# Expert-row store of the mixture-of-experts layer: the indirect scatter into the DRAM row buffer now uses an add

A Trainium2 kernel in raw Bass, reviewed for correctness before it was run.

## The reference

~~~python
import numpy as np
import jax
import jax.numpy as jnp
def _softmax(x, axis=-1):
    return jax.nn.softmax(x, axis=axis)
def _gelu(x):
    return jax.nn.gelu(x, approximate=True)
def _silu(x):
    return jax.nn.silu(x)
def _sigmoid(x):
    return jax.nn.sigmoid(x)
def _layernorm(x, axis=-1, eps=1e-05):
    m = jnp.mean(x, axis=axis, keepdims=True)
    v = jnp.var(x, axis=axis, keepdims=True)
    return (x - m) / jnp.sqrt(v + eps)
def _scatter_add(tgt, idx, src, axis=0):
    return tgt.at[idx].add(src)
def _segment_sum(src, seg, n):
    return jax.ops.segment_sum(src, seg, n)
kernel_name = 'mk_prb_d2_jaxref_r8_96c548'
def setup_inputs(seed: int=0):
    np.random.seed(seed)
    _w = jnp.asarray
    def _L0_attn_setup():
        import jax, jax.numpy as jnp
        import numpy as np
        from jax import lax
        B_SZ, L, D_INNER, D_STATE, DT_RANK = (2, 256, 256, 16, 64)
        key = jax.random.key(seed)
        k = jax.random.split(key, 6)
        x = jax.random.normal(k[0], (B_SZ, L, D_INNER), dtype=jnp.float32)
        A = jnp.tile(jnp.arange(1, D_STATE + 1, dtype=jnp.float32)[None, :], (D_INNER, 1))
        A_log = jnp.log(A)
        D = jnp.ones((D_INNER,), dtype=jnp.float32)
        dt_init_std = DT_RANK ** (-0.5)
        W_x = jax.random.normal(k[1], (DT_RANK + 2 * D_STATE, D_INNER), dtype=jnp.float32) * D_INNER ** (-0.5)
        W_dt = jax.random.uniform(k[2], (D_INNER, DT_RANK), dtype=jnp.float32, minval=-dt_init_std, maxval=dt_init_std)
        dt = jnp.exp(jax.random.uniform(k[3], (D_INNER,), dtype=jnp.float32) * (np.log(0.1) - np.log(0.001)) + np.log(0.001))
        dt = jnp.clip(dt, 0.001, None)
        b_dt = dt + jnp.log(-jnp.expm1(-dt))
        return {'x': x, 'A_log': A_log, 'D': D, 'W_x': W_x, 'W_dt': W_dt, 'b_dt': b_dt}
    _L0_attn_in = _L0_attn_setup()
    def _L0_ffn_setup():
        import jax, jax.numpy as jnp
        import numpy as np
        B, S, D, H = (4, 256, 256, 1024)
        def fwht(x):
            orig_shape = x.shape
            n = orig_shape[-1]
            x = x.reshape(-1, n)
            h = 1
            while h < n:
                xb = x.reshape(-1, n // (2 * h), 2, h)
                a = xb[:, :, 0, :]
                b = xb[:, :, 1, :]
                x = jnp.stack([a + b, a - b], axis=2).reshape(-1, n)
                h *= 2
            scale = jnp.asarray(1.0 / np.sqrt(n), dtype=x.dtype)
            return (x * scale).reshape(orig_shape)
        key = jax.random.key(seed)
        kx, k1, k2, k3 = jax.random.split(key, 4)
        x = jax.random.normal(kx, (B, S, D), dtype=jnp.float32)
        W1 = jax.random.normal(k1, (H, D), dtype=jnp.float32) * (1.0 / np.sqrt(D))
        W2 = jax.random.normal(k2, (D, H), dtype=jnp.float32) * (1.0 / np.sqrt(H))
        W3 = jax.random.normal(k3, (H, D), dtype=jnp.float32) * (1.0 / np.sqrt(D))
        return {'x': x, 'W1': W1, 'W2': W2, 'W3': W3}
    _L0_ffn_in = _L0_ffn_setup()
    def _L1_attn_setup():
        import jax, jax.numpy as jnp
        import numpy as np
        EMBED_DIM = 256
        NUM_HEADS = 16
        HEAD_DIM = EMBED_DIM // NUM_HEADS
        D_K = 128
        SCALE = 1.0 / float(np.sqrt(HEAD_DIM))
        LAYER_DEPTH = 6 / 12
        BATCH, SEQ = (2, 256)
        key = jax.random.key(seed)
        ks = jax.random.split(key, 8)
        return {'hidden_states': jax.random.normal(ks[0], (BATCH, SEQ, EMBED_DIM), jnp.float32), 'c_attn_w': jax.random.normal(ks[1], (EMBED_DIM, 3 * EMBED_DIM), jnp.float32) * 0.02, 'c_attn_b': jax.random.normal(ks[2], (3 * EMBED_DIM,), jnp.float32) * 0.02, 'c_proj_w': jax.random.normal(ks[3], (EMBED_DIM, EMBED_DIM), jnp.float32) * 0.02, 'c_proj_b': jax.random.normal(ks[4], (EMBED_DIM,), jnp.float32) * 0.02, 'cam_gate': jax.random.normal(ks[5], (D_K,), jnp.float32) * 0.1, 'cam_w0': jax.random.normal(ks[6], (1,), jnp.float32), 'cam_w1': jax.random.normal(ks[7], (1,), jnp.float32)}
    _L1_attn_in = _L1_attn_setup()
    def _L1_ffn_setup():
        import jax, jax.numpy as jnp
        import numpy as np
        B, S, D = (4, 128, 256)
        H = 512
        NE = 8
        TOPK = 2
        key = jax.random.key(seed)
        ks = jax.random.split(key, 9)
        s = lambda fan_in: 1.0 / np.sqrt(fan_in)
        return {'x': jax.random.normal(ks[0], (B, S, D), dtype=jnp.float32), 'W1': jax.random.normal(ks[1], (NE, D, H), dtype=jnp.float32) * s(D), 'b1': jnp.zeros((NE, H), dtype=jnp.float32), 'W2': jax.random.normal(ks[2], (NE, H, H), dtype=jnp.float32) * s(H), 'b2': jnp.zeros((NE, H), dtype=jnp.float32), 'W3': jax.random.normal(ks[3], (NE, H, D), dtype=jnp.float32) * s(H), 'b3': jnp.zeros((NE, D), dtype=jnp.float32), 'Wg': jax.random.normal(ks[4], (D, NE), dtype=jnp.float32) * s(D), 'bg': jnp.zeros((NE,), dtype=jnp.float32)}
    _L1_ffn_in = _L1_ffn_setup()
    _d = {'L0_attn_x': _L0_attn_in['x'], 'L0_attn_A_log': _L0_attn_in['A_log'], 'L0_attn_D': _L0_attn_in['D'], 'L0_attn_W_x': _L0_attn_in['W_x'], 'L0_attn_W_dt': _L0_attn_in['W_dt'], 'L0_attn_b_dt': _L0_attn_in['b_dt'], 'L0_ffn_W1': _L0_ffn_in['W1'], 'L0_ffn_W2': _L0_ffn_in['W2'], 'L0_ffn_W3': _L0_ffn_in['W3'], 'L1_attn_c_attn_w': _L1_attn_in['c_attn_w'], 'L1_attn_c_attn_b': _L1_attn_in['c_attn_b'], 'L1_attn_c_proj_w': _L1_attn_in['c_proj_w'], 'L1_attn_c_proj_b': _L1_attn_in['c_proj_b'], 'L1_attn_cam_gate': _L1_attn_in['cam_gate'], 'L1_attn_cam_w0': _L1_attn_in['cam_w0'], 'L1_attn_cam_w1': _L1_attn_in['cam_w1'], 'L1_ffn_W1': _L1_ffn_in['W1'], 'L1_ffn_b1': _L1_ffn_in['b1'], 'L1_ffn_W2': _L1_ffn_in['W2'], 'L1_ffn_b2': _L1_ffn_in['b2'], 'L1_ffn_W3': _L1_ffn_in['W3'], 'L1_ffn_b3': _L1_ffn_in['b3'], 'L1_ffn_Wg': _L1_ffn_in['Wg'], 'L1_ffn_bg': _L1_ffn_in['bg']}
    _x0 = _d['L0_attn_x']
    _d['L0_attn_x'] = jax.random.normal(jax.random.fold_in(jax.random.key(seed), 1), (4, 256, 256), dtype=_x0.dtype)
    del _x0
    return _d
def reference(L0_attn_x, L0_attn_A_log, L0_attn_D, L0_attn_W_x, L0_attn_W_dt, L0_attn_b_dt, L0_ffn_W1, L0_ffn_W2, L0_ffn_W3, L1_attn_c_attn_w, L1_attn_c_attn_b, L1_attn_c_proj_w, L1_attn_c_proj_b, L1_attn_cam_gate, L1_attn_cam_w0, L1_attn_cam_w1, L1_ffn_W1, L1_ffn_b1, L1_ffn_W2, L1_ffn_b2, L1_ffn_W3, L1_ffn_b3, L1_ffn_Wg, L1_ffn_bg):
    def _L0_attn_ref(x, A_log, D, W_x, W_dt, b_dt):
        import jax, jax.numpy as jnp
        import numpy as np
        from jax import lax
        B_SZ, L, D_INNER, D_STATE, DT_RANK = (2, 256, 256, 16, 64)
        A = -jnp.exp(A_log)
        xp = jnp.einsum('bld,pd->blp', x, W_x)
        delta_p = xp[..., :DT_RANK]
        B_proj = xp[..., DT_RANK:DT_RANK + D_STATE]
        C_proj = xp[..., DT_RANK + D_STATE:]
        delta = jax.nn.softplus(jnp.einsum('blr,dr->bld', delta_p, W_dt) + b_dt)
        A_bar = jnp.exp(jnp.einsum('bld,dn->bldn', delta, A))
        Bx = jnp.einsum('bld,bln->bldn', delta, B_proj) * x[..., None]
        def step(h, inp):
            Ab_t, bx_t, c_t = inp
            h = Ab_t * h + bx_t
            y_t = jnp.einsum('bdn,bn->bd', h, c_t)
            return (h, y_t)
        h0 = jnp.zeros((x.shape[0], D_INNER, D_STATE), dtype=x.dtype)
        _, ys = lax.scan(step, h0, (A_bar.transpose(1, 0, 2, 3), Bx.transpose(1, 0, 2, 3), C_proj.transpose(1, 0, 2)))
        y = ys.transpose(1, 0, 2)
        return y + x * D
    def _L0_ffn_ref(x, W1, W2, W3):
        import jax, jax.numpy as jnp
        import numpy as np
        B, S, D, H = (4, 256, 256, 1024)
        def fwht(x):
            orig_shape = x.shape
            n = orig_shape[-1]
            x = x.reshape(-1, n)
            h = 1
            while h < n:
                xb = x.reshape(-1, n // (2 * h), 2, h)
                a = xb[:, :, 0, :]
                b = xb[:, :, 1, :]
                x = jnp.stack([a + b, a - b], axis=2).reshape(-1, n)
                h *= 2
            scale = jnp.asarray(1.0 / np.sqrt(n), dtype=x.dtype)
            return (x * scale).reshape(orig_shape)
        up_gate = jnp.einsum('bsd,hd->bsh', x, W1)
        up_lin = jnp.einsum('bsd,hd->bsh', x, W3)
        hidden = jax.nn.silu(up_gate) * up_lin
        hidden = fwht(hidden)
        out = jnp.einsum('bsh,dh->bsd', hidden, W2)
        return out
    def _L1_attn_ref(hidden_states, c_attn_w, c_attn_b, c_proj_w, c_proj_b, cam_gate, cam_w0, cam_w1):
        import jax, jax.numpy as jnp
        import numpy as np
        EMBED_DIM = 256
        NUM_HEADS = 16
        HEAD_DIM = EMBED_DIM // NUM_HEADS
        D_K = 128
        SCALE = 1.0 / float(np.sqrt(HEAD_DIM))
        LAYER_DEPTH = 6 / 12
        BATCH, SEQ = (2, 256)
        qkv = hidden_states @ c_attn_w + c_attn_b
        Q, K, V = jnp.split(qkv, 3, axis=2)
        attn_scores = jnp.einsum('bse,bte->bst', Q, K) * SCALE
        Q_cam, K_cam, V_cam = (Q[:, :, :D_K], K[:, :, :D_K], V[:, :, :D_K])
        base_A = jax.lax.stop_gradient(jax.nn.softmax(jnp.einsum('bsd,btd->bst', Q_cam, K_cam) * SCALE, axis=-1))
        layer_weight = jax.nn.sigmoid(cam_w0[0] + cam_w1[0] * LAYER_DEPTH)
        cam_ctx = jnp.einsum('bst,btd->bsd', base_A, V_cam)
        cam_bias = jnp.einsum('bsd,btd->bst', jnp.tanh(cam_ctx * cam_gate), K_cam)
        cam_bias = cam_bias * (SCALE * layer_weight)
        final_attn = jax.nn.softmax(attn_scores + cam_bias, axis=-1)
        context = jnp.einsum('bst,bte->bse', final_attn, V)
        output = context @ c_proj_w + c_proj_b
        return output
    def _L1_ffn_ref(x, W1, b1, W2, b2, W3, b3, Wg, bg):
        import jax, jax.numpy as jnp
        import numpy as np
        B, S, D = (4, 128, 256)
        H = 512
        NE = 8
        TOPK = 2
        gate_logits = jnp.einsum('bsd,dn->bsn', x, Wg) + bg
        gate_weights = jax.nn.softmax(gate_logits, axis=-1)
        topv, topi = jax.lax.top_k(gate_weights, TOPK)
        h = jax.nn.gelu(jnp.einsum('bsd,ndh->nbsh', x, W1) + b1[:, None, None, :], approximate=False)
        h = jax.nn.gelu(jnp.einsum('nbsh,nhf->nbsf', h, W2) + b2[:, None, None, :], approximate=False)
        eo = jnp.einsum('nbsf,nfd->nbsd', h, W3) + b3[:, None, None, :]
        comb = jnp.sum(jax.nn.one_hot(topi, NE, dtype=x.dtype) * topv[..., None], axis=-2)
        out = jnp.einsum('nbsd,bsn->bsd', eo, comb)
        return out
    x = L0_attn_x
    xn = _layernorm(x, axis=-1)
    x = x + _L0_attn_ref(xn, L0_attn_A_log, L0_attn_D, L0_attn_W_x, L0_attn_W_dt, L0_attn_b_dt) + _L0_ffn_ref(xn, L0_ffn_W1, L0_ffn_W2, L0_ffn_W3)
    xn = _layernorm(x, axis=-1)
    x = x + _L1_attn_ref(xn, L1_attn_c_attn_w, L1_attn_c_attn_b, L1_attn_c_proj_w, L1_attn_c_proj_b, L1_attn_cam_gate, L1_attn_cam_w0, L1_attn_cam_w1) + _L1_ffn_ref(xn, L1_ffn_W1, L1_ffn_b1, L1_ffn_W2, L1_ffn_b2, L1_ffn_W3, L1_ffn_b3, L1_ffn_Wg, L1_ffn_bg)
    return x
_drawn_inputs = setup_inputs
def setup_inputs(seed=0):
    import zlib
    import numpy as np
    out = dict(_drawn_inputs(seed))
    spreads = {'L0_attn_D': (1.0, 0.2),
     'L1_ffn_b1': (0.0, 2.0),
     'L1_ffn_b2': (0.0, 1.835),
     'L1_ffn_b3': (0.0, 1.218),
     'L1_ffn_bg': (0.0, 1.144)}
    factors = {'L1_attn_c_attn_w': 8.0,
     'L1_attn_c_attn_b': 8.0,
     'L1_attn_c_proj_w': 8.0,
     'L1_attn_c_proj_b': 19.167,
     'L1_attn_cam_gate': 8.0}
    for name, (base, spread) in spreads.items():
        noise = np.random.default_rng([zlib.crc32(name.encode()), seed]).standard_normal(out[name].shape)
        drawn = base * np.exp(spread * noise) if base else spread * noise
        out[name] = jnp.asarray(drawn.astype(out[name].dtype))
    for name, factor in factors.items():
        out[name] = (out[name] * factor).astype(out[name].dtype)
    return out
~~~

## The kernel before

This version passed the check below.

Parts that the change does not touch are left out, as marked.

~~~python
from contextlib import ExitStack
import concourse.bass as bass
from concourse import mybir
F32 = mybir.dt.float32
BF16 = mybir.dt.bfloat16
I32 = mybir.dt.int32
U32 = mybir.dt.uint32
ALU = mybir.AluOpType
ACT = mybir.ActivationFunctionType
AX = mybir.AxisListType
P = 128
BATCH, SEQ, D = 4, 256, 256
TOK = BATCH * SEQ
NT = TOK // P
DH = D // P
NS, RANK = 16, 64
H0 = 1024
HC = H0 // P
QT_ = 4
QW = TOK // QT_
UNITS = NS * DH
UPQ = UNITS // QT_
NE, HM = 8, 512
KM = HM // P
MT = 2 * NT + NE - 1
BANK_OF_QK = (0, 1, 2, 3, 4, 5, 0, 1)
EPS = 1e-5
SCALE = 0.25
V_BDT, V_D, V_ALOG, V_QKB, V_GATE, V_W0, V_W1, V_B1, V_B2, V_WG, V_END = (
    0, 2, 4, 36, 40, 41, 42, 43, 75, 107, 123)
R_VB, R_PB, R_BG, R_END = 0, 256, 512, 520
C_ID, C_HAD, C_KEY, C_TILE, C_END = 0, 128, 256, 264, 264 + MT
B_TRI, B_ONE, B_END = 0, 128, 256
def build(nc, x, wx, wdt, w1, w3, w2, vecs, rows, consts, bconsts, sel, cattn, cproj,
          mw1, mw2, mw3, b3, zeros, home_of, no_home, out):
    assert UPQ == HC and UNITS == QT_ * UPQ
    with ExitStack() as ctx:
        def sb(name, shape, dt=F32):
            return ctx.enter_context(nc.sbuf_tensor(name, shape, dt))
        def sem(name):
            return ctx.enter_context(nc.semaphore(name))
# ... lines 42 to 119 left out
        raw2 = area_d[:, 1024:1536]
        yout = area_d[:, 1536:1792]
        h1T = area_e[:, 0:512].rearrange("p (k t) -> p k t", k=KM)
        h2T = area_e[:, 512:1024].rearrange("p (k t) -> p k t", k=KM)
        picked = [area_c[:].rearrange("p (t d) -> p t d", t=NT),
                  nrmT[:].rearrange("p k t -> p (k t)").rearrange("p (t d) -> p t d", t=NT)]
        xbuf = nc.dram_tensor("dispatched", (MT * P, D), F32, kind="Internal").ap()
        home_buf = nc.dram_tensor("homes", (P * MT, 1), I32, kind="Internal").ap()
        ybuf = nc.dram_tensor("expert_rows", (2 * TOK + MT * P, D), F32, kind="Internal").ap()
        psum = ctx.enter_context(nc.psum_tensor("psum", [P, 8, 512], F32))
        def bank(i, n=1):
            return psum[:, i:i + n, :].rearrange("p b n -> p (b n)")
        L = {n: sem(f"load_{n}") for n in ("x", "x2", "wx", "wdt", "w1", "w3", "w2", "vec", "row", "cst", "bcst", "sel",
                                           "cattn", "cproj", "zero", "mw1", "mw2", "mw1_late", "mw2_late", "mw3", "b3", "home", "no_home")}
        dve_chain, act_chain, pool_chain = sem("dve_chain"), sem("act_chain"), sem("pool_chain")
        out_done = sem("out_done")
        stats_done = sem("stats_done")
        var_ready, sqrt_ready, nrm_ready, nrmT_ready = (
            sem("var_ready"), sem("sqrt_ready"), sem("nrm_ready"), sem("nrmT_ready"))
        turned = sem("turned")
        fly_ready, had_ready, down_ready = sem("fly_ready"), sem("had_ready"), sem("down_ready")
        rank_ready, rank_copied, bc_ready, bc_done = sem("rank_ready"), sem("rank_copied"), sem("bc_ready"), sem("bc_done")
        z_ready, absexp_done, onepl_done, log_done, amat_ready, delta_ready, z_read = (
            sem("z_ready"), sem("absexp_done"), sem("onepl_done"), sem("log_done"), sem("amat_ready"),
            sem("delta_ready"), sem("z_read"))
        decay_zero, less_lost = sem("decay_zero"), sem("less_lost")
        b_ready, c_ready, decay_ready = sem("b_ready"), sem("c_ready"), sem("decay_ready")
        bx_done, scan_done, yc_done, y_added = sem("bx_done"), sem("scan_done"), sem("yc_done"), sem("y_added")
        up_ready, up_read, th_ready, prod_done, hid_ready, hid_used, acc_free = (
            sem("up_ready"), sem("up_read"), sem("th_ready"), sem("prod_done"), sem("hid_ready"), sem("hid_used"),
            sem("acc_free"))
        sumT_ready, late_sumT_ready, back_ready, x1_ready = sem("sumT_ready"), sem("late_sumT_ready"), sem("back_ready"), sem("x1_ready")
        z2_ready, lw_ready = sem("z2_ready"), sem("lw_ready")
        logits_ready, soft_in, soft_out, top2_ready, e2_ready, mask_ready, prefix_ready, slots_ready = (
            sem("logits_ready"), sem("soft_in"), sem("soft_out"), sem("top2_ready"), sem("e2_ready"),
            sem("mask_ready"), sem("prefix_ready"), sem("slots_ready"))
        owner_ready, comb_ready, combT_ready, combT_done = (
            sem("owner_ready"), sem("comb_ready"), sem("combT_ready"), sem("combT_done"))
        scattered, homes_scattered, homes_loaded, home_ready, home_read = sem("scattered"), sem("homes_scattered"), sem("homes_loaded"), sem("home_ready"), sem("home_read")
        bias_added, proj_added = sem("bias_added"), sem("proj_added")
        qk_ready, qk_done, v_ready, v_done = sem("qk_ready"), sem("qk_done"), sem("v_ready"), sem("v_done")
        scores_ready, bias_ready, exp_done, probs_ready, probsT_ready, probsT_done = (
            sem("scores_ready"), sem("bias_ready"), sem("exp_done"), sem("probs_ready"), sem("probsT_ready"),
            sem("probsT_done"))
        context_ready, tanh_done, query_done, ctx_done = (
            sem("context_ready"), sem("tanh_done"), sem("query_done"), sem("ctx_done"))
        x_loaded, x_turned, xT_ready, l1_ready, r1_ready, t1_ready, h1_ready = (
            sem("x_loaded"), sem("x_turned"), sem("xT_ready"), sem("l1_ready"), sem("r1_ready"), sem("t1_ready"),
            sem("h1_ready"))
        l2_ready, r2_ready, t2_ready, h2_ready, l3_ready, y_ready, y_stored = (
            sem("l2_ready"), sem("r2_ready"), sem("t2_ready"), sem("h2_ready"), sem("l3_ready"), sem("y_ready"),
            sem("y_stored"))
        picked_ready = [sem(f"picked_ready{g}") for g in range(NT // 2)]
        proj_ready, first_added, out_ready = sem("proj_ready"), sem("first_added"), sem("out_ready")
        block = ctx.enter_context(nc.Block())
        def attention_steps():
            return [[(s // 3, s % 3, b) for b in range(BATCH) for s in [d - b // 2] if 0 <= s < 6]
                    for d in range(BATCH // 2 + 5)]
        def nth(which, b):
            turns = sorted((3 * p + i // 2, i, p) for p in range(2) for i in range(BATCH))
            return turns.index((3 * which + b // 2, b, which)) + 1
        def n_of(q, c):
            return q * (UPQ // DH) + c // DH
        @block.sync
        def _(sp):
            x_t = x.rearrange("(t p) d -> p t d", p=P)
            sp.dma_start(res[:, 0:4, :], x_t[:, 0:4, :]).then_inc(L["x"], 16)
            sp.dma_start(res[:, 4:8, :], x_t[:, 4:8, :]).then_inc(L["x2"], 16)
            sp.dma_start(cst[:], consts).then_inc(L["cst"], 16)
            sp.dma_start(vec[:], vecs).then_inc(L["vec"], 16)
            sp.dma_start(wx_sb, wx.rearrange("(k p) m -> p k m", p=P)).then_inc(L["wx"], 16)
            sp.dma_start(wdt_sb, wdt).then_inc(L["wdt"], 16)
            sp.dma_start(gate_w, w1.rearrange("(k p) h -> p k h", p=P)).then_inc(L["w1"], 16)
            sp.dma_start(lin_w, w3.rearrange("(k p) h -> p k h", p=P)).then_inc(L["w3"], 16)
            sp.dma_start(bcst[:], bconsts.bitcast(BF16)).then_inc(L["bcst"], 16)
            sp.dma_start(row[:], rows).then_inc(L["row"], 16)
            sp.dma_start(cattn_sb[:, :, 0:3 * D], cattn.rearrange("(k p) n -> p k n", p=P)).then_inc(L["cattn"], 16)
            sp.dma_start(cproj_sb[:], cproj.rearrange("(k p) n -> p k n", p=P)).then_inc(L["cproj"], 16)
            e1 = mw1.rearrange("e (k p) n -> p e k n", p=P)
            e2_ = mw2.rearrange("e (k p) n -> p e k n", p=P)
            e3 = mw3.rearrange("e (k p) n -> p e k n", p=P)
            sp.dma_start(xbuf, zeros).then_inc(L["zero"], 16)
            sp.dma_start(home_buf, no_home).then_inc(L["no_home"], 16)
            sp.dma_start(home_sb[:], home_of).then_inc(L["home"], 16)
            for e in range(6):
                sp.dma_start(moe_w1[:, e], e1[:, e]).then_inc(L["mw1"], 16)
                sp.dma_start(moe_w2[:, e], e2_[:, e]).then_inc(L["mw2"], 16)
            sp.wait_ge(hid_used, UNITS + 2)
            sp.wait_ge(b_ready, UNITS)
            sp.wait_ge(c_ready, UNITS)
            for e in (6, 7):
                sp.dma_start(moe_w1[:, e], e1[:, e]).then_inc(L["mw1_late"], 16)
            for e in range(NE):
                sp.dma_start(moe_w3[:, e], e3[:, e]).then_inc(L["mw3"], 16)
            sp.wait_ge(sumT_ready, 2)
            sp.wait_ge(late_sumT_ready, 2)
            for e in (6, 7):
                sp.dma_start(moe_w2[:, e], e2_[:, e]).then_inc(L["mw2_late"], 16)
            sp.wait_ge(qk_ready, 8)
            sp.dma_start(b3_sb, b3).then_inc(L["b3"], 16)
            def load_x(m):
                sp.dma_start(xin, xbuf[bass.ds(m * P, P), :]).then_inc(x_loaded, 16)
            sp.wait_ge(scattered, 16 * 2 * NT)
            load_x(0)
            for m in (1, 2, 3):
                sp.wait_ge(x_turned, m)
                load_x(m)
            sp.wait_ge(homes_scattered, 16 * 2 * NT)
            sp.dma_start(homes[:], home_buf.rearrange("(p m) one -> p (m one)", p=P)).then_inc(homes_loaded, 16)
            with sp.Fori(1, MT - 3) as m:
                sp.wait_ge(x_turned, m + 3)
                load_x(m + 3)
            y_t = ybuf[0:2 * TOK].rearrange("(k t p) d -> p k t d", k=2, p=P)
            sp.wait_ge(y_stored, 16 * MT)
            for g in range(NT // 2):
                sp.dma_start(picked[0][:, 2 * g:2 * g + 2, :], y_t[:, 0, 2 * g:2 * g + 2, :]).then_inc(picked_ready[g], 16)
            out_t = out.rearrange("(t p) d -> p t d", p=P)
            for g in range(NT // 2):
                sp.wait_ge(out_ready, 2 * g + 2)
                sp.dma_start(out_t[:, 2 * g:2 * g + 2, :], res[:, 2 * g:2 * g + 2, :]).then_inc(out_done, 16)
            sp.wait_ge(out_done, 16 * (NT // 2))
        @block.gpsimd
        def _(pool):
            pool.dma_start(down_w.rearrange("p (c d) -> p c d", c=HC),
                           w2.rearrange("(c p) d -> p c d", p=P)).then_inc(L["w2"], 16)
            pool.dma_start(sel_w, sel.bitcast(BF16).rearrange("p (s m) -> p s m", m=P)).then_inc(L["sel"], 16)
            nc.gpsimd.memset(bc_split[96:128, :], 0.0).then_inc(hid_ready, 2)
            pool.wait_ge(hid_ready, 2)
            pool.wait_ge(L["w2"], 16)
            src, dst = down_w, fly
            done = 0
            for stage, half in enumerate((1, 2, 4)):
                a = src.rearrange("p (g two n) -> p g two n", two=2, n=half * D)
                o = dst.rearrange("p (g two n) -> p g two n", two=2, n=half * D)
                if stage:
                    pool.wait_ge(fly_ready, 2 * stage)
                nc.gpsimd.tensor_tensor(o[:, :, 0, :], a[:, :, 0, :], a[:, :, 1, :], ALU.add).then_inc(fly_ready, 1)
                nc.gpsimd.tensor_tensor(o[:, :, 1, :], a[:, :, 0, :], a[:, :, 1, :], ALU.subtract).then_inc(fly_ready, 1)
                src, dst = dst, src
            for k in range(DH):
                pool.wait_ge(z_read, 2 * k + 2)
                pool.wait_ge(onepl_done, k + 1)
                nc.gpsimd.tensor_tensor(delta[:, k, :], delta[:, k, :], area_g[:, TOK * k:TOK * k + TOK],
                                        ALU.subtract).then_inc(less_lost, 1)
            pool.wait_ge(nrmT_ready, 4)
            pool.wait_ge(L["vec"], 16)
            for k in range(DH):
                nc.gpsimd.tensor_scalar(yacc[:, k, :], nrmT[:, k, :], vec[:, V_D + k:V_D + k + 1], None,
                                        ALU.mult).then_inc(y_added, 1)
            def add_state(c):
                nc.gpsimd.tensor_tensor(yacc[:, c % 2, :], yacc[:, c % 2, :], state[:, c % 2, :],
                                        ALU.add).then_inc(y_added, 1)
            def unit(q, c, late=False, last=False):
                u = q * UPQ + c
                g = gl[c % 2]
                pool.wait_ge(th_ready, u + 1)
                nc.gpsimd.tensor_tensor(g[:, 0:QW], g[:, 0:QW], g[:, QW:2 * QW], ALU.mult).then_inc(prod_done, 1)
                pool.wait_ge(prod_done, u + 1)
                pool.wait_ge(hid_used, u + 1)
                nc.gpsimd.tensor_tensor(hid[c % 2], g[:, 0:QW], th[c % 2], ALU.mult).then_inc(hid_ready, 1)
                if late:
                    return
                n = u - last
                pool.wait_ge(yc_done, n + 1)
                pool.wait_ge(y_added, n + 1)
                add_state(c - last)
            with pool.Fori(0, QT_ - 1) as q:
                for c in range(UPQ):
                    unit(q, c)
            for c in range(UPQ):
                unit(QT_ - 1, c, late=(c == UPQ - 2), last=(c == UPQ - 1))
            pool.wait_ge(acc_free, QT_ + 1)
            pool.wait_ge(y_added, UNITS + 2)
            for g in (2, 3):
                t = slice(g * QW, g * QW + QW)
                nc.gpsimd.tensor_tensor(yacc[:, :, t], yacc[:, :, t], ffn_out[:, :, t], ALU.add).then_inc(late_sumT_ready, 1)
            pool.wait_ge(nrm_ready, 2 * NT)
            pool.wait_ge(L["row"], 16)
            nc.gpsimd.tensor_tensor(res[:], res[:], row[:, R_PB:R_PB + D].unsqueeze(1).to_broadcast([P, NT, D]),
                                    ALU.add).then_inc(bias_added, 1)
            def at(slots, k, t):
                return bass.IndirectOffsetOnAxis(ap=slots[:, k, t:t + 1], axis=0)
            pool.wait_ge(L["zero"], 16)
            pool.wait_ge(slots_ready, 1)
            for t in range(NT):
                for k in range(2):
                    pool.indirect_dma_start(out=xbuf, out_offset=at(slot, k, t), in_=nrm[:, t, :],
                                            in_offset=None).then_inc(scattered, 16)
            pool.wait_ge(slots_ready, 2)
            pool.wait_ge(L["no_home"], 16)
            pool.wait_ge(L["home"], 16)
            for t in range(NT):
                for k in range(2):
                    pool.indirect_dma_start(out=home_buf, out_offset=at(home_slot, k, t),
                                            in_=home_sb[:, k * NT + t:k * NT + t + 1],
                                            in_offset=None).then_inc(homes_scattered, 16)
            def store_y(m):
                nc.gpsimd.tensor_copy(home[:], homes[:, bass.ds(m, 1)]).then_inc(home_ready, 1)
                pool.wait_ge(home_ready, m + 1)
                pool.wait_ge(y_ready, m + 2)
                nc.gpsimd.tensor_tensor(home_seen[:], home[:], home[:], ALU.add).then_inc(home_read, 1)
                pool.indirect_dma_start(out=ybuf, out_offset=bass.IndirectOffsetOnAxis(ap=home[:, 0:1], axis=0),
                                        in_=yout, in_offset=None).then_inc(y_stored, 16)
            pool.wait_ge(homes_loaded, 16)
            store_y(0)
            with pool.Fori(1, MT) as m:
                pool.wait_ge(home_read, m)
                pool.wait_ge(y_stored, 16 * m)
                store_y(m)
        @block.scalar
        def _(act):
            act.wait_ge(var_ready, 1)
            nc.scalar.activation(ln_s[:], ln_v[:], ACT.Sqrt).then_inc(sqrt_ready, 1)
            act.wait_ge(L["vec"], 16)
            nc.scalar.activation(amat[:], vec[:, V_ALOG:V_ALOG + 2 * NS], ACT.Exp).then_inc(act_chain, 1)
            act.wait_ge(act_chain, 1)
            nc.scalar.mul(amat[:], amat[:], -1.0).then_inc(amat_ready, 1)
            for g in (0, 2):
                act.wait_ge(turned, g + 1)
                nc.scalar.copy(nrmT[:, g // 2, 0:512], bank(g)).then_inc(nrmT_ready, 1)
            act.wait_ge(rank_ready, 1)
            nc.scalar.copy(area_f[0:RANK, 0:TOK], bank(0, 2)[0:RANK, :]).then_inc(rank_copied, 1)
            for k in range(DH):
                z, e = bank(2 + 2 * k, 2), area_g[:, TOK * k:TOK * k + TOK]
                act.wait_ge(z_ready, k + 1)
                nc.scalar.activation(e, z, ACT.Abs, bias=vec[:, V_BDT + k:V_BDT + k + 1]).then_inc(z_read, 1)
                act.wait_ge(z_read, 2 * k + 1)
                nc.scalar.activation(e, e, ACT.Exp, scale=-1.0).then_inc(absexp_done, 1)
                nc.scalar.activation(delta[:, k, :], z, ACT.Relu, bias=vec[:, V_BDT + k:V_BDT + k + 1]).then_inc(z_read, 1)
            act.wait_ge(bc_ready, 1)
            act.wait_ge(hid_ready, 2)
            nc.scalar.copy(bc_split[0:96, :], bank(6, 2)[0:96, :]).then_inc(bc_done, 1)
            for k in range(DH):
                act.wait_ge(onepl_done, k + 1)
                nc.scalar.activation(loan2[:, TOK * k:TOK * k + TOK], loan2[:, TOK * k:TOK * k + TOK],
                                     ACT.Ln).then_inc(log_done, 1)
            act.wait_ge(z2_ready, 1)
            nc.scalar.activation(lw[:, 1:2], lw[:, 0:1], ACT.Tanh, scale=0.5).then_inc(lw_ready, 1)
            for g, b in enumerate((0, 1, 6, 7)):
                act.wait_ge(had_ready, g + 1)
                nc.scalar.mul(down_w[:, 512 * g:512 * g + 512], bank(b), 0.5 / H0 ** 0.5).then_inc(down_ready, 1)
            act.wait_ge(decay_zero, 1)
            act.wait_ge(delta_ready, 1)
            def decays(q, c):
                act.wait_ge(scan_done, q * UPQ + c + 1)
                nc.scalar.activation(decay[:, c % 2, :].rearrange("p (b t) -> p b t", b=BATCH)[:, :, 1:SEQ],
                                     delta[:, c % 2, :].rearrange("p (b t) -> p b t", b=BATCH)[:, :, 1:SEQ],
                                     ACT.Exp, scale=amat[:, bass.ds((c % DH) * NS + n_of(q, c), 1)]).then_inc(decay_ready, 1)
            def unit(q, c, last_quarter):
                u = q * UPQ + c
                if not (last_quarter and c == UPQ - 1):
                    decays(*((q, c + 1) if c + 1 < UPQ else (q + 1, 0)))
                act.wait_ge(up_ready, u + 1)
                act.wait_ge(hid_ready, u + 1)
                nc.scalar.copy(gl[c % 2], bank(6)).then_inc(up_read, 1)
                nc.scalar.activation(th[c % 2], bank(6)[:, 0:QW], ACT.Tanh, scale=0.5).then_inc(up_read, 1)
                act.wait_ge(up_read, 2 * u + 4)
                nc.scalar.add(th[c % 2], th[c % 2], 1.0).then_inc(th_ready, 1)
            def quarter(q, last_quarter):
                for c in range(UPQ):
                    unit(q, c, last_quarter)
                act.wait_ge(hid_used, q * UPQ + UPQ + 2)
                nc.scalar.copy(ffn_out[:, :, bass.ds(q * QW, QW)],
                               bank(7).rearrange("p (k t) -> p k t", k=DH)).then_inc(acc_free, 1)
            act.wait_ge(amat_ready, 1)
            decays(0, 0)
            with act.Fori(0, QT_ - 1) as q:
                quarter(q, False)
            quarter(QT_ - 1, True)
            act.wait_ge(var_ready, 2)
            nc.scalar.activation(ln_s[:], ln_v[:], ACT.Sqrt).then_inc(sqrt_ready, 1)
            for g in (0, 2):
                act.wait_ge(turned, 4 + g + 1)
                nc.scalar.copy(nrmT[:, g // 2, 0:512], bank(g)).then_inc(nrmT_ready, 1)
            def qk_out(g):
                m, t = g // 2, g % 2
                act.wait_ge(qk_ready, g + 1)
                dst = (qT, kT)[m // 2][:, m % 2, 512 * t:512 * t + 512]
                nc.scalar.activation(dst, bank(BANK_OF_QK[g]), ACT.Identity, bias=vec[:, V_QKB + m:V_QKB + m + 1]).then_inc(qk_done, 1)
            act.wait_ge(soft_in, 1)
            nc.scalar.activation(expd, logit, ACT.Exp).then_inc(soft_out, 1)
            for g in range(2):
                qk_out(g)
            act.wait_ge(top2_ready, 1)
            nc.scalar.activation(e2, top2, ACT.Exp).then_inc(e2_ready, 1)
            for g in range(2, 8):
                qk_out(g)
            act.wait_ge(combT_ready, 1)
            act.wait_ge(qk_ready, 8)
            nc.scalar.copy(combT, bank(4, 2)[0:NE, :]).then_inc(combT_done, 1)
            for steps in attention_steps():
                for which, step, b in steps:
                    a_bank, b_bank = (2 * b, 2 * b + 1) if which == 0 else (2 * b + 1, 2 * b)
                    if step == 0:
                        act.wait_ge(bias_ready, nth(which, b))
                        for i in range(2):
                            nc.scalar.activation(probs[:, b, i, :], bank(a_bank)[:, SEQ * i:SEQ * i + SEQ], ACT.Exp,
                                                 bias=smax[:, which, b, i:i + 1], scale=SCALE,
                                                 accum_out=ssum[:, which, b, i:i + 1]).then_inc(exp_done, 1)
                    if step == 1:
                        act.wait_ge(probsT_ready, nth(which, b))
                        nc.scalar.copy(probsT[:, b].rearrange("p k t -> p (k t)"), bank(b_bank)).then_inc(probsT_done, 1)
                    if step == 2 and which == 0:
                        act.wait_ge(context_ready, nth(0, b))
                        nc.scalar.activation(probs[:, b, 0, :], bank(a_bank)[:, 0:SEQ], ACT.Tanh,
                                             scale=vec[:, V_GATE:V_GATE + 1]).then_inc(tanh_done, 1)
                    if step == 2 and which == 1:
                        act.wait_ge(context_ready, nth(1, b))
                        act.wait_ge(slots_ready, 2)
                        act.wait_ge(combT_ready, 1)
                        nc.scalar.copy(ctxT[:, :, SEQ * b:SEQ * b + SEQ],
                                       bank(a_bank).rearrange("p (k t) -> p k t", k=DH)).then_inc(ctx_done, 1)
            def gelus(src, dst, bias_col, e, done):
                for k in range(KM):
                    last = nc.scalar.activation(dst[:, k, :], bank(src)[:, P * k:P * k + P], ACT.Gelu,
                                                bias=vec[:, bass.ds(bias_col + KM * e + k, 1)])
                last.then_inc(done, 1)
            def layer1_out(m, first_tile=False):
                e = act.value_load(owner[0:1, bass.ds(m, 1)], min_val=0, max_val=NE - 1)
                act.wait_ge(t1_ready, m + 1)
                if not first_tile:
                    act.wait_ge(l2_ready, m)
                gelus(2, h1T, V_B1, e, h1_ready)
            def layer2_out(m, first_tile=False):
                e = act.value_load(owner[0:1, bass.ds(m, 1)], min_val=0, max_val=NE - 1)
                act.wait_ge(t2_ready, m + 1)
                if not first_tile:
                    act.wait_ge(l3_ready, m)
                gelus(4, h2T, V_B2, e, h2_ready)
            act.wait_ge(owner_ready, 1)
            layer1_out(0, first_tile=True)
            layer1_out(1)
            layer2_out(0, first_tile=True)
            with act.Fori(1, MT - 1) as m:
                layer1_out(m + 1)
                layer2_out(m)
            layer2_out(MT - 1)
            y_t = ybuf[0:2 * TOK].rearrange("(k t p) d -> p k t d", k=2, p=P)
            act.wait_ge(y_stored, 16 * MT)
            for g in range(NT // 2):
                act.dma_start(picked[1][:, 2 * g:2 * g + 2, :], y_t[:, 1, 2 * g:2 * g + 2, :]).then_inc(picked_ready[g], 16)
        @block.tensor
        def _(pe):
            pe.wait_ge(L["cst"], 16)
            def turn_tiles(phase):
                for g in range(4):
                    k, th4 = g // 2, g % 2
                    for j in range(4):
                        t = 4 * th4 + j
                        if k == 0:
                            pe.wait_ge(nrm_ready, phase * NT + t + 1)
                        last = nc.tensor.transpose(bank(g)[:, P * j:P * j + P], nrm[:, t, P * k:P * k + P], ident)
                    last.then_inc(turned, 1)
            turn_tiles(0)
            pe.wait_ge(nrmT_ready, 4)
            pe.wait_ge(L["wx"], 16)
            def project_norm(cols, b, ready):
                m = cols.stop - cols.start
                for t in range(2):
                    for k in range(DH):
                        last = nc.tensor.matmul(bank(b + t)[0:m, :], wx_sb[:, k, cols], nrmT[:, k, 512 * t:512 * t + 512],
                                                start=(k == 0), stop=(k == DH - 1))
                last.then_inc(ready, 1)
            project_norm(slice(0, RANK), 0, rank_ready)
            pe.wait_ge(rank_copied, 1)
            pe.wait_ge(L["wdt"], 16)
            for k in range(DH):
                for t in range(2):
                    last = nc.tensor.matmul(bank(2 + 2 * k + t), wdt_sb[:, P * k:P * k + P],
                                            area_f[0:RANK, 512 * t:512 * t + 512], start=True, stop=True)
                last.then_inc(z_ready, 1)
            project_norm(slice(RANK, RANK + 96), 6, bc_ready)
            pe.wait_ge(fly_ready, 6)
            for g, b in enumerate((0, 1, 6, 7)):
                if g == 2:
                    pe.wait_ge(bc_done, 2)
                nc.tensor.matmul(bank(b), hadamard, fly[:, 512 * g:512 * g + 512], start=True, stop=True).then_inc(had_ready, 1)
            def select(b, which, n):
                for t in range(2):
                    last = nc.tensor.matmul(bank(b + t), sel_w[:, bass.ds(which * NS + n, 1), :].rearrange("p s m -> p (s m)"),
                                            bc_split[:, 512 * t:512 * t + 512], start=True, stop=True)
                return last
            def up(q, c):
                for i, w in enumerate((gate_w, lin_w)):
                    for k in range(DH):
                        last = nc.tensor.matmul(bank(6)[:, QW * i:QW * i + QW], w[:, k, P * c:P * c + P],
                                                nrmT[:, k, bass.ds(q * QW, QW)], start=(k == 0), stop=(k == DH - 1))
                return last
            pe.wait_ge(L["sel"], 16)
            pe.wait_ge(L["w1"], 16)
            pe.wait_ge(L["w3"], 16)
            pe.wait_ge(hid_ready, 2)
            pe.wait_ge(bc_done, 5)
# ... lines 513 to 710 left out
        def _(dve):
# ... lines 712 to 716 left out
            def normalise(phase):
# ... lines 718 to 720 left out
                link(ins)
                nc.vector.tensor_scalar(ln_v[:], mv[:, :, 1], EPS, None, ALU.add).then_inc(var_ready, 1)
                dve.wait_ge(sqrt_ready, phase + 1)
                link(nc.vector.reciprocal(ln_r[:], ln_s[:]))
# ... lines 725 to 748 left out
            for k in range(DH):
                dve.wait_ge(absexp_done, k + 1)
                link(nc.vector.tensor_scalar(u1[:, k, :], e[:, k, :], 1.0, None, ALU.add))
                nc.vector.scalar_tensor_tensor(e[:, k, :], u1[:, k, :], -1.0, e[:, k, :], ALU.add,
                                               ALU.subtract).then_inc(onepl_done, 1)
# ... lines 754 to 835 left out
            link(nc.vector.tensor_tensor(logit, logit, wide(top), ALU.subtract))
            nc.vector.tensor_scalar(first, logit, 0.0, None, ALU.is_equal).then_inc(soft_in, 1)
            dve.wait_ge(soft_in, 1)
            def lowest(choice):
# ... lines 840 to 858 left out
            dve.wait_ge(comb_ready, 1)
            link(nc.vector.tensor_scalar(tile_int, bank(7)[:, NT * NE:NT * NE + NE], float(P - 1), None, ALU.add))
            link(nc.vector.tensor_scalar(tile_int, tile_int, 7, None, ALU.logical_shift_right))
            link(nc.vector.tensor_copy(tiles8, tile_int))
            link(nc.vector.tensor_scalar(ones8, tiles8, 0.0, None, ALU.is_ge))
            link(nc.vector.tensor_tensor_scan(upto8, ones8, tiles8, 0.0, ALU.mult, ALU.add))
            link(nc.vector.tensor_tensor(base8, upto8, tiles8, ALU.subtract))
            link(nc.vector.tensor_scalar(base8, base8, float(P), None, ALU.mult))
            link(nc.vector.tensor_tensor(place, bank(7)[:, 0:NT * NE].rearrange("p (t e) -> p t e", e=NE),
                                         over_tiles(base8), ALU.add))
# ... lines 869 to 878 left out
            link(nc.vector.tensor_reduce(owner_f, hits, AX.X, ALU.add))
            link(nc.vector.tensor_scalar(owner_f, owner_f, float(NE - 1), None, ALU.min))
            nc.vector.tensor_copy(owner[:], owner_f).then_inc(owner_ready, 1)
            dve.wait_ge(owner_ready, 1)
            row_of, tile_of = (area_g[:, 900 + 16 * i:916 + 16 * i].bitcast(U32).rearrange("p (k t) -> p k t", k=2)
                               for i in range(2))
            nc.vector.tensor_scalar(row_of, slot[:], P - 1, None, ALU.bitwise_and).then_inc(dve_chain, 1)
            chain[0] += 1
            link(nc.vector.tensor_scalar(tile_of, slot[:], 7, None, ALU.logical_shift_right))
            link(nc.vector.scalar_tensor_tensor(home_slot[:], row_of, float(MT), tile_of, ALU.mult, ALU.add))
            nc.vector.memset(ln_t[:, 4:5], 0.0).then_inc(slots_ready, 1)
            for steps in attention_steps():
                for which, step, b in steps:
                    if step == 0:
                        src = bank(2 * b + which).rearrange("p (i t) -> p i t", i=2)
                        dve.wait_ge(scores_ready, nth(which, b))
                        link(nc.vector.tensor_reduce(smax[:, which, b, :], src, AX.X, ALU.max))
                        nc.vector.tensor_scalar(smax[:, which, b, :], smax[:, which, b, :], -SCALE, None,
                                                ALU.mult).then_inc(bias_ready, 1)
                for which, step, b in steps:
                    if step == 0:
                        dve.wait_ge(exp_done, 2 * nth(which, b))
                        link(nc.vector.reciprocal(sinv[:, which, b, :], ssum[:, which, b, :]))
                        for i in range(2):
                            ins = nc.vector.tensor_scalar(probs[:, b, i, :], probs[:, b, i, :], sinv[:, which, b, i:i + 1], None,
                                                          ALU.mult)
                        ins.then_inc(probs_ready, 1)
# ... lines 906 to 921 left out
            def y_out(m):
                dve.wait_ge(l3_ready, m + 1)
                dve.wait_ge(home_ready, m + 1)
                nc.vector.tensor_copy(yout, bank(5)[:, 0:D]).then_inc(y_ready, 1)
            def expert_step(m, first_tile=False, left=MT):
                raw_out(raw2, 3, l2_ready, t2_ready, r2_ready, m, first_tile)
# ... lines 928 to 962 left out
def _layouts(v):
# ... lines 964 to 988 left out
    return {
        "x": f("L0_attn_x").reshape(TOK, D), "wx": np.concatenate([wx[:RANK].T, bc, bc, bc], axis=1),
        "wdt": f("L0_attn_W_dt").T, "w1": f("L0_ffn_W1").T, "w3": f("L0_ffn_W3").T, "w2": f("L0_ffn_W2").T,
        "vecs": vecs, "rows": np.broadcast_to(rows[None], (P, R_END)), "consts": consts, "bconsts": bconsts,
        "sel": sel.reshape(P, -1), "cattn": f("L1_attn_c_attn_w"), "cproj": f("L1_attn_c_proj_w"),
        "mw1": f("L1_ffn_W1"), "mw2": f("L1_ffn_W2"), "mw3": f("L1_ffn_W3"), "b3": f("L1_ffn_b3"),
        "zeros": np.zeros((MT * P, D), np.float32),
        "home_of": (np.arange(2 * NT)[None] * P + np.arange(P)[:, None]).astype(np.int32),
        "no_home": np.arange(2 * TOK, 2 * TOK + MT * P, dtype=np.int32).reshape(MT, P).T.reshape(P * MT, 1),
    }
def kernel(**inputs):
# ... lines 1000 to 1004 left out
    args = [nc.dram_tensor(n, a.shape, mybir.dt.from_np(a.dtype), kind="ExternalInput").ap() for n, a in arrays.items()]
    result = nc.dram_tensor("out_0", (TOK, D), F32, kind="ExternalOutput").ap()
# ... lines 1007 to 1010 left out
~~~

## The change

Each of the 23 expert tiles finishes as 128 rows in `yout`, and the Pool queue scatters those rows to their home rows in the DRAM buffer `ybuf`. The change makes that scatter combine with the destination through `compute_op=ALU.add`, so that each expert row is accumulated into its home row during the DMA. The slot layout, the semaphores and the later loads of `picked` stay as they were.

~~~diff
--- before.py
+++ after.py
@@ -318,9 +318,9 @@
                 pool.wait_ge(home_ready, m + 1)
                 pool.wait_ge(y_ready, m + 2)
                 nc.gpsimd.tensor_tensor(home_seen[:], home[:], home[:], ALU.add).then_inc(home_read, 1)
                 pool.indirect_dma_start(out=ybuf, out_offset=bass.IndirectOffsetOnAxis(ap=home[:, 0:1], axis=0),
-                                        in_=yout, in_offset=None).then_inc(y_stored, 16)
+                                        in_=yout, in_offset=None, compute_op=ALU.add).then_inc(y_stored, 16)
             pool.wait_ge(homes_loaded, 16)
             store_y(0)
             with pool.Fori(1, MT) as m:
                 pool.wait_ge(home_read, m)
~~~

## The check

The check is the build for the chip, then a run in the instruction-level simulator with its race detector on. The run must end, and the outputs must be finite and agree with the reference within bounds. The ways it can end:

A. it passes
B. a data race: two accesses to the same memory (SBUF, PSUM or DRAM) that nothing orders, a PSUM bank conflict among them
C. a semaphore race: a wait that different increments can meet, or an increment or clear that is not ordered with a wait and can change what the wait sees
D. deadlock or hang: instructions wait on each other for ever, whether the build finds the cycle, the simulator stops, or the run times out
E. NaN or inf turns up in an output or on the way
F. wrong values: finite, but they differ from the reference by more than the check allows
G. a read of memory that was never written or still holds another tile's data, or an access out of bounds
H. the build refuses the kernel: no space, an operand or instruction that the hardware rules do not allow, or a check of the builder such as low-precision accumulation
I. the chip stops the program with an error

## The review, before the run

**Destination contents, the place of least trust.** `ybuf` is `nc.dram_tensor("expert_rows", (2 * TOK + MT * P, D), F32, kind="Internal")`. With MT = 2·8+8−1 = 23 it has 2048 + 2944 = 4992 rows of 256 floats.

A plain scatter only writes its destination. With `compute_op=ALU.add` the DMA also reads it: new row = old row + `yout` row. So something must have written `ybuf` before `store_y(0)`.

The sync, Pool and Activation streams are shown in full, and they are where the kernel issues its DMAs. `sp.dma_start(xbuf, zeros)` clears the dispatch buffer and `sp.dma_start(home_buf, no_home)` fills the home table. No DMA fills `ybuf`. The load semaphores agree: `zero` and `no_home` exist, and nothing corresponding exists for `ybuf`. Its only writer is the changed line.

The homes are distinct. `home_of` gives values 0..2047, one per (choice, token) pair, and `no_home` gives 2048..4991, one per slot. Every row below 2048 therefore receives exactly one add, and the old value is always the memory's initial content. In the simulator that content is NaN, and NaN plus a finite row is NaN.

**Path to the output.** Both loads read all of rows 0..2047: `picked[0]` through `y_t[:, 0, ...]` on sync and `picked[1]` through `y_t[:, 1, ...]` on Activation. These are combined into `res`, which goes to `out`. Scaling by a gate weight does not remove a NaN, so the whole output is affected. A simulator that checks values on the way would stop at the first add or at a later consumer.

**Ordering of successive adds.** Each add is now a read-modify-write. The Trainium skill's "DMA: Bandwidth & Descriptors" says such a DMA must wait for earlier accesses of the same bytes. The loop does `pool.wait_ge(y_stored, 16 * m)` before `store_y(m)`, so one scatter is in flight at a time. After `store_y(0)` and trips 1..22, `y_stored` is 16·23. Both readers wait for `16 * MT`. No race here.

**Duplicate indices in one DMA.** The same page says repeated destinations lose addends in an accumulating scatter. Within one tile the 128 homes are distinct, because `home_buf` holds unique real homes and unique spare rows. Safe.

**Source tile `yout`.** DVE writes it in `y_out(m)` after `dve.wait_ge(home_ready, m + 1)`. Pool raises `home_ready` for tile m only after waiting for `y_stored >= 16 * m`, so the previous scatter has finished reading. The scatter waits on `y_ready >= m + 2`, which the change does not touch and which held before. Safe.

**Index tile `home`.** It is rewritten only after `home_read >= m` and `y_stored >= 16 * m`. Pool reads it behind `home_ready >= m + 1`. Unchanged and safe.

**Semaphores and hang.** The DMA still increments `y_stored` by 16. No wait or count changed, so there is no new deadlock or semaphore race.

**Build rules.** The add is issued from Pool. The DMA page says accumulate belongs to the software descriptor path and describes an accumulate-add scatter. Source and destination are both F32, so there is no cast. The largest index is 4991 in a 4992-row buffer, so bounds hold. A refusal looks unlikely.

**Numerics if the buffer happened to be zero.** One add onto zero per home would reproduce the old result exactly. The change would pass only with that initial content, and no line supplies it. On a real chip the result would depend on whatever the DRAM held.

**Which symptom comes first.** The fault is a read of never-written DRAM. An SBUF slot check or a bounds check would not catch it, since the access is in bounds and belongs to no earlier tile. The NaN fill is what exposes it, so non-finite values are the expected report. A direct uninitialised-read report is the main alternative.

Chances: A 6%, B 4%, C 1%, D 1%, E 67%, F 4%, G 12%, H 4%, I 1%.

Forecast: E

## The result

The version produced NaN or inf.

~~~text
NonfiniteError: expert_rows has 65536 nan elements, 100%
~~~

## The repair

A later version passed the same check. Against the failing version:

~~~diff
--- before.py
+++ after.py
@@ -313,19 +313,19 @@
                     pool.indirect_dma_start(out=home_buf, out_offset=at(home_slot, k, t),
                                             in_=home_sb[:, k * NT + t:k * NT + t + 1],
                                             in_offset=None).then_inc(homes_scattered, 16)
             def store_y(m):
                 nc.gpsimd.tensor_copy(home[:], homes[:, bass.ds(m, 1)]).then_inc(home_ready, 1)
                 pool.wait_ge(home_ready, m + 1)
                 pool.wait_ge(y_ready, m + 2)
                 nc.gpsimd.tensor_tensor(home_seen[:], home[:], home[:], ALU.add).then_inc(home_read, 1)
                 pool.indirect_dma_start(out=ybuf, out_offset=bass.IndirectOffsetOnAxis(ap=home[:, 0:1], axis=0),
-                                        in_=yout, in_offset=None, compute_op=ALU.add).then_inc(y_stored, 16)
+                                        in_=yout, in_offset=None).then_inc(y_stored, 16)
             pool.wait_ge(homes_loaded, 16)
             store_y(0)
             with pool.Fori(1, MT) as m:
                 pool.wait_ge(home_read, m)
                 pool.wait_ge(y_stored, 16 * m)
                 store_y(m)
         @block.scalar
         def _(act):
             act.wait_ge(var_ready, 1)
@@ -370,25 +370,28 @@
                 if not (last_quarter and c == UPQ - 1):
                     decays(*((q, c + 1) if c + 1 < UPQ else (q + 1, 0)))
                 act.wait_ge(up_ready, u + 1)
                 act.wait_ge(hid_ready, u + 1)
                 nc.scalar.copy(gl[c % 2], bank(6)).then_inc(up_read, 1)
                 nc.scalar.activation(th[c % 2], bank(6)[:, 0:QW], ACT.Tanh, scale=0.5).then_inc(up_read, 1)
                 act.wait_ge(up_read, 2 * u + 4)
                 nc.scalar.add(th[c % 2], th[c % 2], 1.0).then_inc(th_ready, 1)
             def quarter(q, last_quarter):
-                for c in range(UPQ):
+                for c in range(1, UPQ):
                     unit(q, c, last_quarter)
+                if not last_quarter:
+                    unit(q + 1, 0, False)
                 act.wait_ge(hid_used, q * UPQ + UPQ + 2)
                 nc.scalar.copy(ffn_out[:, :, bass.ds(q * QW, QW)],
                                bank(7).rearrange("p (k t) -> p k t", k=DH)).then_inc(acc_free, 1)
             act.wait_ge(amat_ready, 1)
             decays(0, 0)
+            unit(0, 0, False)
             with act.Fori(0, QT_ - 1) as q:
                 quarter(q, False)
             quarter(QT_ - 1, True)
             act.wait_ge(var_ready, 2)
             nc.scalar.activation(ln_s[:], ln_v[:], ACT.Sqrt).then_inc(sqrt_ready, 1)
             for g in (0, 2):
                 act.wait_ge(turned, 4 + g + 1)
                 nc.scalar.copy(nrmT[:, g // 2, 0:512], bank(g)).then_inc(nrmT_ready, 1)
             def qk_out(g):
~~~

## Which parts matter

Each of these was run through the same check:

- only the part of the repair at lines 322 to 322 (from `in_=yout, in_offset=None, compute_op=ALU.add).then_inc(y_stored, 16)`) of the failing version: passed the check
- only the part of the repair at lines 379 to 381 (from `for c in range(UPQ):`) of the failing version: read memory that it had not written, or went out of bounds ("RuntimeError: Attempt to read data for sbuf tensor area_f (id: 14) accessed memory that's partially uninitialized")

## Why

**The fault.** The changed scatter ends in `in_=yout, in_offset=None, compute_op=ALU.add).then_inc(y_stored, 16)`. A plain scatter only writes its destination rows. With the add, the DMA reads each destination row, adds the `yout` row and writes the sum back; the Trainium skill's "DMA: Bandwidth & Descriptors" describes an accumulating DMA this way.

The destination is `ybuf = nc.dram_tensor("expert_rows", (2 * TOK + MT * P, D), F32, kind="Internal").ap()`. Its 4992 rows have no other writer in the sync, Pool and Activation streams. `sp.dma_start(xbuf, zeros)` clears the dispatch buffer and `sp.dma_start(home_buf, no_home)` fills the home table, but nothing fills `ybuf`.

The simulator fills memory that was never written with NaN. Each home row receives one add, because `home_of` gives every (choice, token) pair its own number from 0 to 2047. So each of those rows ends as NaN plus a finite row, which is NaN.

**The message.** It reports 65536 elements of `expert_rows`, all NaN. One scatter moves 128 × 256 = 32768 elements, and the whole tensor has 4992 × 256 = 1277952, so neither size fits.

A load of `y_t[:, k, 2 * g:2 * g + 2, :]` covers 128 partitions × 2 token tiles × 256 = 65536. The count therefore matches one of the eight `picked` loads, four on sync and four on Activation.

Both streams first pass `wait_ge(y_stored, 16 * MT)`, which is 368, so all 23 scatters had finished. Going by the count, the adds had produced NaN without a report, and the check spoke when the rows were read back. That all 256 rows were NaN fits a fault in every add, not a few misplaced rows.

**The repair.** The run with only the part at line 322 passed. That part removes `compute_op=ALU.add`, so the scatter overwrites its rows and no longer reads the old content. This is a cure and not a silencing: each row has exactly one contribution, so there is nothing to accumulate.

**The rest of the repair.** The reordering in `quarter` and the added `unit(0, 0, False)` move when the Activation engine runs the feed-forward units of the first layer. They do not touch `ybuf` and are not needed, since line 322 alone passes.

The part at lines 379 to 381, taken alone, read unwritten bytes of `area_f`. It starts each quarter at `c = 1` and runs `unit(q + 1, 0, False)` at the end of the first three. The `unit(0, 0, False)` that supplies the first unit is inserted further down, after `decays(0, 0)`, outside those lines. Without it the Activation stream never runs unit (0, 0), a different fault made by splitting the repair. How that leads to the particular read of `area_f` depends on layout lines that are left out.

**Another way.** Clearing rows 0 to 2047 of `ybuf` before `store_y(0)`, with a wait for that DMA, should also give the right values and keep the add (not run).

**Not settled.** The message does not say which of the eight loads raised it, nor why the simulator did not object to the add's own read of unwritten DRAM.

## On a chip

It can do harm on a chip too: the code gives `ybuf` no initial value, and the skill page on DMA says an accumulate reads its destination, so each row would hold the buffer's leftover content plus the expert row. What that DRAM holds at the start is not shown; zeros would give the right values, and anything else would be added to them.

## The review in hindsight

The review was right. The deciding step was asking what the new operation reads: "With `compute_op=ALU.add` the DMA also reads it", followed by a search of the DMA streams for a writer, which ended in "No DMA fills `ybuf`". Counting the home numbers then showed one add per row, so the initial content reaches every row that is loaded.

It chose E over G on the ground that the access is in bounds and belongs to no earlier tile, so that the NaN fill is what exposes it, and it kept a direct uninitialised-read report as the main alternative. The run ended in E; why no such report came is not settled.

One point stayed open that code could have narrowed. "A simulator that checks values on the way would stop at the first add or at a later consumer" gives no sizes. A scatter moves 32768 elements and a `picked` load 65536, so with both numbers written down the later message could have been matched to the `picked` loads at once.

## What to carry to other kernels

When a DMA changes from a plain write to an accumulate, its destination becomes an input: find the line that initialises every destination row, and the wait that orders it before the first accumulate. If each row receives one contribution and holds nothing that must be kept, ask whether the accumulate is needed at all. When a non-finite report gives an element count, compare it with the size of each access to that tensor; the match can show that the report came from a later reader and not from the instruction at fault.
